# A change to a kernel

A Trainium2 kernel in raw Bass. Each change is traced through the code before it is run; then its result is given, and at the end why.

## The inputs

From the reference program:

~~~python
kernel_name = 'mk_flamingo_gated_d2_seqx_r8_b98d10'
~~~

The reference program's inputs, by name, type and shape:

~~~text
x: float32 [32, 128, 128]
ctx_1024: float32 [32, 128, 128]
g_xattn: float32 [2]
g_ffn: float32 [2]
L0_xattn_Wq: float32 [128, 128]
L0_xattn_bq: float32 [128]
L0_xattn_Wk: float32 [128, 128]
L0_xattn_bk: float32 [128]
L0_xattn_Wv: float32 [128, 128]
L0_xattn_bv: float32 [128]
L0_xattn_Wo: float32 [128, 128]
L0_xattn_bo: float32 [128]
L0_ffn_ln_scale: float32 [128]
L0_ffn_ln_bias: float32 [128]
L0_ffn_attn_w: float32 [128, 128]
L0_ffn_attn_b: float32 [128]
L0_ffn_gate_w: float32 [8, 128]
L0_ffn_w1: float32 [8, 128, 512]
L0_ffn_b1: float32 [8, 512]
L0_ffn_w2: float32 [8, 512, 128]
L0_ffn_b2: float32 [8, 128]
L0_ffn_next_w: float32 [128, 128]
L0_ffn_next_b: float32 [128]
L1_xattn_Wq: float32 [128, 1024]
L1_xattn_Wk: float32 [128, 1024]
L1_xattn_Wv: float32 [128, 1024]
L1_xattn_Wo: float32 [1024, 128]
L1_xattn_bo: float32 [128]
L1_ffn_router_w: float32 [8, 128]
L1_ffn_gate_w: float32 [8, 352, 128]
L1_ffn_up_w: float32 [8, 352, 128]
L1_ffn_down_w: float32 [8, 128, 352]
~~~

## The kernel

This version passes the check below. Parts that the changes do not touch are left out, as marked.

~~~python
from contextlib import ExitStack
import numpy as np
import concourse.bass as bass
from concourse import mybir
ALU = mybir.AluOpType
ACT = mybir.ActivationFunctionType
F32 = mybir.dt.float32
F16 = mybir.dt.float16
BF16 = mybir.dt.bfloat16
I32 = mybir.dt.int32
AX = mybir.AxisListType
P = 128
B = 32
PAIRS = B // 2
H = 16
# ... lines 16 to 32 left out
SPLIT_STEP = SPLIT // (SPLIT_TO - SPLIT_FROM)
ROW = P + 4
def both_products(nc, out, pairs, start=True, stop=True):
    last = None
    for n, (lhsT, rhs) in enumerate(pairs):
        last = nc.tensor.matmul(out, lhsT, rhs, start=start and n == 0, stop=stop and n == len(pairs) - 1,
                                skip_group_check=True)
# ... lines 40 to 42 left out
def prepare(nc, ctx, normed, raw, A, k):
    def sb(name, shape, dt=F32):
        return ctx.enter_context(nc.sbuf_tensor(name, shape, dt))
# ... lines 46 to 51 left out
    k.tg = sb("tg", [P, 4])
# ... lines 53 to 68 left out
    k.M_hi, k.M_lo = k.M[:, 0], k.M[:, 1]
# ... lines 70 to 81 left out
    k.rows_cleared = ctx.enter_context(nc.semaphore("rows_cleared"))
    k.x_landed = ctx.enter_context(nc.semaphore("x_landed"))
    k.ffn0_landed = ctx.enter_context(nc.semaphore("ffn0_landed"))
    k.norms = Norms(nc, normed, k)
    k.pick_strip = k.norms.shared[:, 1, 1].rearrange("p u n -> p (u n)").bitcast(BF16).rearrange("p (j n) -> p j n", j=4)
    k.w_raw = raw.enter_context(nc.sbuf_tensor("w_raw", [P, SPLIT], F32))
    k.wvT = raw.enter_context(nc.sbuf_tensor("wvT", [P, H // 2, P], F32))
    k.wo1 = raw.enter_context(nc.sbuf_tensor("wo1", [P, H // 2, P], F32))
    k.norms.xn = k.w_raw[:, 0:8 * P].rearrange("p (w s u n) -> p w s u n", w=2, s=2, u=2)
    k.late_landed = ctx.enter_context(nc.semaphore("late_landed"))
    k.folded = ctx.enter_context(nc.semaphore("folded"))
    k.M_hi_ready = ctx.enter_context(nc.semaphore("M_hi_ready"))
    k.M_lo_ready = ctx.enter_context(nc.semaphore("M_lo_ready"))
    k.split_landed = ctx.enter_context(nc.semaphore("split_landed"))
    k.first_rows = [ctx.enter_context(nc.semaphore("first_rows_" + name)) for name in ("0", "1", "2")]
    k.second_rows = ctx.enter_context(nc.semaphore("second_rows"))
    k.rows_landed = [ctx.enter_context(nc.semaphore("rows_landed_" + name)) for name in ("even", "odd")]
    k.down_landed = ctx.enter_context(nc.semaphore("down_landed"))
    with ExitStack() as tmp:
        def tb(name, shape, dt=F32):
            return tmp.enter_context(nc.sbuf_tensor(name, shape, dt))
        def sem(name):
            return tmp.enter_context(nc.semaphore(name))
# ... lines 105 to 109 left out
        banks = [tmp.enter_context(nc.psum_tensor(f"setup_bank{n}", [P, 512], F32)) for n in range(7)]
        names = "small_landed g_landed tg_ready zeroed const_ready moved_ready split_hi numbered centred".split()
        small_landed, g_landed, tg_ready, zeroed, const_ready, moved_ready, split_hi, numbered, centred = map(sem, names)
        with nc.Block() as block:
# ... lines 114 to 131 left out
            def _(pool):
# ... lines 133 to 143 left out
                for half in range(2):
                    nc.gpsimd.affine_select(out=k.pick_half[:, :, :], in_=k.pick_half[:, :, :], compare_op=ALU.not_equal,
                                            fill=1.0, base=-HD1 * half, pattern=[[-1, H // 2], [0, P]], channel_multiplier=1)\
                        .then_inc(const_ready, 1)
                    pool.wait_ge(const_ready, 7 + half)
# ... lines 149 to 155 left out
            def _(act):
                act.wait_ge(g_landed, 32)
                nc.scalar.activation(k.tg[:, :], k.gates[:, :], ACT.Tanh).then_inc(tg_ready, 1)
            @block.tensor
            def _(pe):
                pe.wait_ge(const_ready, 2)
                pe.wait_ge(small_landed, 16 * 7)
                for n in range(6):
                    nc.tensor.transpose(banks[n][:, 0:P], small[:, n, :], k.ident[:, :]).then_inc(moved_ready, 1)
                pe.wait_ge(centred, 3)
                nc.tensor.transpose(banks[6][:, 0:E], router_c[:, :], k.ident[0:E, 0:E]).then_inc(moved_ready, 1)
            @block.vector
            def _(dve):
# ... lines 169 to 185 left out
                for n in range(3):
                    dve.wait_ge(moved_ready, n + 1)
                    nc.vector.tensor_copy(k.w0T_hi[:, n, :], banks[n][:, 0:P]).then_inc(split_hi, 1)
                for n in range(3):
                    dve.wait_ge(split_hi, n + 1)
                    nc.vector.tensor_tensor(k.w0T_lo[:, n, :], banks[n][:, 0:P], k.w0T_hi[:, n, :], ALU.subtract).then_inc(split_hi, 1)
                dve.wait_ge(moved_ready, 7)
                dve.wait_ge(tg_ready, 1)
                nc.vector.tensor_scalar(k.wo0[:, :], banks[3][:, 0:P], k.tg[:, 0:1], None, ALU.mult).then_inc(split_hi, 1)
                nc.vector.tensor_copy(k.attn_wT[:, :], banks[4][:, 0:P]).then_inc(split_hi, 1)
                nc.vector.tensor_copy(k.next_wT[:, :], banks[5][:, 0:P]).then_inc(split_hi, 1)
                nc.vector.tensor_copy(k.routerT[:, :], banks[6][:, 0:E]).then_inc(split_hi, 1)
                dve.wait_ge(split_hi, 10)
                dve.wait_ge(zeroed, 9)
def keep_awake(nc, k, bank, count):
    for n in range(count):
        nc.tensor.matmul(bank[:, :], k.pick_half[:, 0, :], k.pick_half[:, 0:4, :].rearrange("p h n -> p (h n)"), start=True, stop=True)
# ... lines 203 to 206 left out
LOADS = 4
FIRST_LOADS = 16 * (2 + 5)
TOKEN_LOADS = 16 * 2 * (LOADS - 1)
def load_tokens(sp, A, k, n, landed):
    some = slice(n * (B // LOADS), (n + 1) * (B // LOADS))
    sp.dma_start(k.x_sb[:, some, 0:P], A["x"][some].rearrange("b t d -> t b d")).then_inc(landed, 16)
    sp.dma_start(k.ctx_sb[:, some, :], A["ctx_1024"][:, some]).then_inc(landed, 16)
def load_weights(nc, sp, A, k):
# ... lines 215 to 219 left out
    for t, name in ((k.wvT, "L1_xattn_Wv"), (k.wo1, "L1_xattn_Wo")):
# ... lines 221 to 238 left out
def load_rows(nc, sp, k, i, landed, before=None):
# ... lines 240 to 247 left out
class Norms:
    def __init__(self, nc, ctx, k):
        def sb(name, shape):
            return ctx.enter_context(nc.sbuf_tensor("n_" + name, shape, F32))
        def sem(name):
            return ctx.enter_context(nc.semaphore("n_" + name))
        self.nc, self.k = nc, k
        self.carrier = sb("carrier", [P, 3])
        self.half = sb("half", [P, 2, 2])
# ... lines 257 to 261 left out
        self.primed, self.bn_done, self.stats_ready, self.var_ready, self.rstd_ready, self.ready = map(
            sem, "primed bn_done stats_ready var_ready rstd_ready ready".split())
    def x(self, n):
        return self.k.x_sb[:, bass.ds(n, 1), 0:P].rearrange("p a n -> p (a n)")
    def prime(self):
        nc = self.nc
        nc.vector.memset(self.half[:, :, :], -0.5).then_inc(self.primed, 1)
        nc.vector.memset(self.carrier[:, 0:2], 0.0).then_inc(self.primed, 1)
    def statistics(self, dve, g, w, wait=True):
        nc = self.nc
        for u in range(2):
            nc.vector.bn_stats(self.bn[:, u, :], self.x(2 * g + u)).then_inc(self.bn_done, 1)
        alone(nc, dve, self.carrier, self.bn_done, 2 * g + 2)
        for u in range(2):
            nc.vector.bn_aggr(self.stats[:, w, u, :], self.bn[:, u, :]).then_inc(self.stats_ready, 1)
        dve.wait_ge(self.stats_ready, 2 * g + 2)
        if wait:
            dve.wait_ge(self.rstd_ready, g - 1)
        nc.vector.tensor_scalar(self.var[:, w, 0, :], self.stats[:, w, :, 1], EPS, None, ALU.add).then_inc(self.var_ready, 1)
        nc.vector.tensor_scalar(self.var[:, w, 1, :], self.stats[:, w, :, 1], 1.0 + EPS, EPS * EPS, ALU.mult, ALU.add).then_inc(self.var_ready, 1)
    def deviations(self, pool, g, w, wait=True):
        pool.wait_ge(self.var_ready, 2 * g + 2)
        if wait:
            pool.wait_ge(self.ready, 4 * (g - 1))
        self.nc.gpsimd.tensor_tensor(self.rstd[:, w, :, :], self.var[:, w, :, :], self.half[:, :, :], ALU.pow).then_inc(self.rstd_ready, 1)
# ... lines 287 to 299 left out
def first_attention(nc, A, k):
# ... lines 301 to 304 left out
    with ExitStack() as ctx:
        def sb(name, shape, dt=F32):
            return ctx.enter_context(nc.sbuf_tensor("l0_" + name, shape, dt))
        def sem(name):
            return ctx.enter_context(nc.semaphore("l0_" + name))
# ... lines 310 to 314 left out
        xn = k.norms.shared[:, 0]
        bias_row = sb("bias_row", [P, P])
        T_hi = sb("T_hi", [P, P], F16)
        T_lo = sb("T_lo", [P, P], F16)
        qk_hi = sb("qk_hi", [P, 2, 2, P], F16)
        qk_lo = sb("qk_lo", [P, 2, 2, P], F16)
        stack = sb("stack", [P, DEEP, 2, 4, P], F16)
        V = sb("V", [P, 2, H, G])
        neg_max = k.norms.shared[:, 1, 0]
        neg_maxT = sb("neg_maxT", [P, P], BF16)
        probs = (k.downT[:, 0:2].rearrange("p c e n -> p (c e n)").rearrange("p (r n) -> p r n", r=R),
                 k.M[:, :, :, :].rearrange("p a h n -> p (a h n)").bitcast(F32).rearrange("p (r n) -> p r n", r=R))
# ... lines 327 to 335 stand in the diff
        (primed, bn_done, stats_ready, norm_step, xn_ready, cT_hi_ready, cT_ready, bias_added, T_moved, T_hi_ready, T_lo_ready, qk_done, qk_hi_ready,
         qk_lo_ready, v_done, V_ready, q_stacked, k_stacked, stack_q, stack_k, scored, max_ready, maxT_moved, maxT_ready, shifted,
         exp_done, pv_done, sums_ready, sums_moved, inv_ready, heads_ready, heads_moved, headsT_ready, projected, x_done, tokens_landed, w_hi_ready) = map(sem, names)
        def row(t, n):
            return t[:, bass.ds(n, 1), 0:P].rearrange("p a n -> p (a n)")
        def every_step(engine, step):
            for n in range(FIRST, DEEP * LOOP[0]):
                step(n, n, lambda ahead, n=n: 0 <= n + ahead < B)
            with engine.Fori(*LOOP) as i:
                for s in range(DEEP):
# ... lines 346 to 358 stand in the diff
                for n in range(1, LOADS):
                    load_tokens(sp, A, k, n, tokens_landed)
                k.ffn0_total = load_weights(nc, sp, A, k)
                for e in range(E):
                    sp.dma_start(k.expert_rows[e * REGION:(e + 1) * REGION, :].rearrange("(j p) w -> p j w", p=P),
                                 k.empty_row[:, :].rearrange("p (a w) -> p a w", a=1).broadcast_to([P, REGION // P, ROW])).then_inc(k.rows_cleared, 16)
            @block.vector
            def _(dve):
                nc.vector.memset(taker[:, :], 0.0).then_inc(primed, 1)
                nc.vector.memset(work[:, :, 2:3], -0.5).then_inc(primed, 1)
                nc.vector.memset(carrier[:, 0:2], 0.0).then_inc(primed, 1)
                nc.vector.memset(work[:, :, 3:4], EPS).then_inc(primed, 1)
# ... lines 371 to 373 left out
                nc.vector.tensor_scalar(bias_row[:, :], k.bo[:, 0, :], k.tg[:, 0:1], None, ALU.mult).then_inc(primed, 1)
                dve.wait_ge(primed, 7)
                def statistics(n, s):
                    if s == B // LOADS:
                        dve.wait_ge(tokens_landed, TOKEN_LOADS)
                    if s >= 2:
                        dve.wait_ge(xn_ready, n - 1)
                    nc.vector.bn_stats(bn[:, s % 2, :], row(k.x_sb, n)).then_inc(bn_done, 1)
                    alone(nc, dve, carrier, bn_done, n + 1)
                    nc.vector.bn_aggr(stats[:, s % 2, :], bn[:, s % 2, :]).then_inc(stats_ready, 1)
                def transposed_lo(n):
                    dve.wait_ge(T_hi_ready, n + 1)
                    nc.vector.tensor_tensor(T_lo[:, :], front_bank[:, 0:P], T_hi[:, :], ALU.subtract).then_inc(T_lo_ready, 1)
                def projected_lo(n, s):
                    dve.wait_ge(qk_hi_ready, 2 * n + 2)
                    for m in range(2):
                        nc.vector.scalar_tensor_tensor(out=qk_lo[:, s % 2, m, :], in0=front_bank[:, (2 + m) * P:(3 + m) * P],
                                                       scalar=k.bias0[:, m:m + 1], in1=qk_hi[:, s % 2, m, :],
                                                       op0=ALU.add, op1=ALU.subtract).then_inc(qk_lo_ready, 1)
                def values(n, s, beside):
# ... lines 394 to 396 left out
                    nc.vector.tensor_tensor(V[:, s % 2, :, 0:D0], front_bank[:, P:2 * P].rearrange("p (h d) -> p h d", h=H),
                                            k.bv0[:, :].rearrange("p (h d) -> p h d", h=H), ALU.add).then_inc(V_ready, 1)
                def maxima(n, s, r):
                    dve.wait_ge(scored, 2 * n + r // 2 + 1)
                    nc.vector.tensor_reduce(neg_max[:, s % 2, G * r:G * r + 4], a_bank[r % 2][:, :].rearrange("p (j n) -> p j n", j=4),
                                            AX.X, ALU.max, negate=True).then_inc(max_ready, 1)
                def maxima_out(n):
                    dve.wait_ge(maxT_moved, n + 1)
                    nc.vector.tensor_copy(neg_maxT[:, :], misc_bank[:, 0:P]).then_inc(maxT_ready, 1)
                def divide(n):
                    O = sum_bank[:, :].rearrange("p (h g) -> p h g", g=G)
# ... lines 408 to 413 left out
                def heads_transposed(n):
                    dve.wait_ge(heads_moved, n + 1)
                    nc.vector.tensor_copy(headsT[:, :], misc_bank[:, P:2 * P]).then_inc(headsT_ready, 1)
                def add_to_x(n):
                    dve.wait_ge(projected, n + 1)
                    dve.wait_ge(bias_added, n + 1)
                    nc.vector.tensor_tensor(row(k.x_sb, n), misc_bank[:, 2 * P:3 * P], row(k.x_sb, n), ALU.add).then_inc(x_done, 1)
                def step(n, s, live):
# ... lines 422 to 431 left out
                    if live(-2):
                        divide(n - 2)
                    if live(1):
                        maxima(n + 1, s + 1, 2)
                    if live(0):
                        values(n, s, live(3))
                    if live(3):
                        projected_lo(n + 3, s + 3)
                    if live(1):
                        maxima(n + 1, s + 1, 3)
                    if live(-2):
                        heads_transposed(n - 2)
# ... lines 444 to 462 stand in the diff
                def step(n, s, live):
                    if not live(5):
                        return
                    b, w = n + 5, (s + 5) % 2
                    pool.wait_ge(stats_ready, b + 1)
                    if s + 5 >= 2:
                        pool.wait_ge(T_moved, b - 1)
                    normalise(nc, pool, stats[:, w, :], row(k.x_sb, b), xn[:, w, 0, :], work[:, w, :], norm_step, 3 * b).then_inc(xn_ready, 1)
                    nc.gpsimd.tensor_copy(row(k.cT_hi, b), row(k.ctx_sb, b)).then_inc(cT_hi_ready, 1)
                    pool.wait_ge(cT_hi_ready, b + 1)
                    nc.gpsimd.tensor_tensor(row(k.cT_lo, b), row(k.ctx_sb, b), row(k.cT_hi, b), ALU.subtract).then_inc(cT_ready, 1)
                    pool.wait_ge(xn_ready, b + 1)
                    nc.gpsimd.tensor_tensor(taker[:, 1:2], taker[:, 0:1], taker[:, 0:1], ALU.add)
                    nc.gpsimd.tensor_tensor(row(k.x_sb, b), row(k.x_sb, b), bias_row[:, :], ALU.add).then_inc(bias_added, 1)
                def split(c):
                    some = bass.ds(c * SPLIT_STEP, SPLIT_STEP)
                    nc.gpsimd.tensor_copy(k.w_hi[:, some], k.w_raw[:, some]).then_inc(w_hi_ready, 1)
                    pool.wait_ge(w_hi_ready, c + 1)
                    nc.gpsimd.tensor_tensor(k.w_lo[:, some], k.w_raw[:, some], k.w_hi[:, some], ALU.subtract)
                for n in range(FIRST, SPLIT_FROM):
                    step(n, n, lambda ahead, n=n: 0 <= n + ahead < B)
                pool.wait_ge(k.split_landed, 16 * 4)
                with pool.Fori(SPLIT_FROM // DEEP, SPLIT_TO // DEEP) as i:
                    for s in range(DEEP):
# ... lines 487 to 494 stand in the diff
                nc.scalar.activation(carrier[:, 2:3], carrier[:, 0:1], ACT.Exp).then_inc(exp_done, R)
                act.wait_ge(k.x_landed, FIRST_LOADS)
                def transposed_hi(n):
                    act.wait_ge(T_moved, n + 1)
                    nc.scalar.activation(T_hi[:, :], front_bank[:, 0:P], ACT.Copy).then_inc(T_hi_ready, 1)
                def projected_hi(n, s):
                    act.wait_ge(qk_done, n + 1)
                    for m in range(2):
                        nc.scalar.activation(qk_hi[:, s % 2, m, :], front_bank[:, (2 + m) * P:(3 + m) * P], ACT.Identity,
                                             bias=k.bias0[:, m:m + 1]).then_inc(qk_hi_ready, 1)
                def stacked(n, s, m, done, ready):
                    act.wait_ge(done, n + 1)
                    nc.scalar.activation(stack[:, s % DEEP, m].rearrange("p j n -> p (j n)"), stack_bank[:, :], ACT.Copy).then_inc(ready, 1)
                def exponentials(n, s, r):
                    act.wait_ge(shifted, 2 * n + r // 2 + 1)
                    nc.scalar.activation(probs[s % 2][:, r, :], b_bank[r % 2][:, :], ACT.Exp, scale=float(D0) ** -0.5).then_inc(exp_done, 1)
                def sums_out(n):
                    act.wait_ge(pv_done, n + 1)
                    nc.scalar.activation(sums[:, :], sum_bank[:, :], ACT.Copy).then_inc(sums_ready, 1)
# ... lines 514 to 517 left out
                    if live(2):
                        stacked(n + 2, s + 2, 0, q_stacked, stack_q)
                    if live(3):
                        projected_hi(n + 3, s + 3)
                    if live(0):
                        for r in (0, 1):
                            exponentials(n, s, r)
                    if live(2):
                        stacked(n + 2, s + 2, 1, k_stacked, stack_k)
                    if live(-1):
                        sums_out(n - 1)
                    if live(4):
                        transposed_hi(n + 4)
# ... lines 531 to 537 stand in the diff
                def transpose(n, s):
                    pe.wait_ge(xn_ready, n + 1)
                    if s >= 1:
                        pe.wait_ge(qk_lo_ready, 2 * n)
                    if s >= 4:
                        pe.wait_ge(V_ready, n - 3)
                    nc.tensor.transpose(front_bank[:, 0:P], xn[:, s % 2, 0, :], k.ident[:, :]).then_inc(T_moved, 1)
                def project(n, beside):
                    if not beside:
                        pe.wait_ge(T_lo_ready, n + 1)
                    pe.wait_ge(cT_ready, n + 1)
                    for m, (hi, lo) in enumerate(((T_hi[:, :], T_lo[:, :]), (row(k.cT_hi, n), row(k.cT_lo, n)))):
                        last = both_products(nc, front_bank[:, (2 + m) * P:(3 + m) * P],
                                             [(v[:, m, :], t) for v, t in ((k.w0T_hi, hi), (k.w0T_lo, hi), (k.w0T_hi, lo))])
                    last.then_inc(qk_done, 1)
                def project_values(n, s, beside):
# ... lines 554 to 558 left out
                    last = both_products(nc, front_bank[:, P:2 * P], [(row(t, n), v[:, 2, :]) for v, t in
                                                                      ((k.w0T_hi, k.cT_hi), (k.w0T_lo, k.cT_hi), (k.w0T_hi, k.cT_lo))])
                    last.then_inc(v_done, 1)
                def stack_up(n, s, m, done):
# ... lines 563 to 566 left out
                    for j in range(4):
                        sel = [k.stack_sel[:, 2 * m + part, 4 * j:4 * j + 4].rearrange("p h c d -> p (h c d)") for part in range(2)]
                        last = both_products(nc, stack_bank[:, j * P:j * P + P], [(sel[0], qk_hi[:, s % 2, m, :]), (sel[1], qk_lo[:, s % 2, m, :])])
                    last.then_inc(done, 1)
                def score_by_query(n, s, unit):
# ... lines 572 to 575 left out
                    for j in range(4):
                        for r in (2 * unit, 2 * unit + 1):
                            rows = slice(G * r, G * r + G)
                            last = nc.tensor.matmul(a_bank[r % 2][:, j * P:j * P + P], stack[rows, s % DEEP, 0, j, :], stack[rows, s % DEEP, 1, j, :],
                                                    start=True, stop=True, tile_position=(G * r, 0))
                    last.then_inc(scored, 1)
                def transpose_maxima(n, s, beside):
# ... lines 583 to 586 left out
                    nc.tensor.transpose(misc_bank[:, 0:P], neg_max[:, s % 2, :], k.ident[:, :]).then_inc(maxT_moved, 1)
                def score_by_key(n, s, unit):
# ... lines 589 to 591 left out
                    for j in range(4):
                        for r in (2 * unit, 2 * unit + 1):
                            rows = slice(G * r, G * r + G)
                            nc.tensor.matmul(b_bank[r % 2][:, j * P:j * P + P], k.pick_strip[rows, j, :], neg_maxT[rows, :],
                                             start=j == 0, stop=False, tile_position=(G * r, 0), skip_group_check=True)
                    for j in range(4):
                        for r in (2 * unit, 2 * unit + 1):
                            rows = slice(G * r, G * r + G)
                            last = nc.tensor.matmul(b_bank[r % 2][:, j * P:j * P + P], stack[rows, s % DEEP, 1, j, :], stack[rows, s % DEEP, 0, j, :],
                                                    start=False, stop=j == 3, tile_position=(G * r, 0), skip_group_check=True)
                    last.then_inc(shifted, 1)
                def weigh(n, s, beside):
# ... lines 604 to 606 left out
                    for j in range(4):
                        for r in range(R):
                            last = nc.tensor.matmul(sum_bank[G * r:G * r + G, j * P:j * P + P], V[:, s % 2, 4 * j + r, :],
                                                    probs[s % 2][:, r, j * P:j * P + P], start=True, stop=True, tile_position=(0, G * r))
                    last.then_inc(pv_done, 1)
                def transpose_sums(n):
                    pe.wait_ge(sums_ready, n + 1)
                    for j in range(4):
                        last = nc.tensor.transpose(sum_bank[:, j * P:j * P + P], sums[:, j * P:j * P + P], k.ident[:, :])
                    last.then_inc(sums_moved, 1)
                def transpose_heads(n, s, beside):
                    pe.wait_ge(heads_ready, n + 1)
                    if not beside and s >= 1:
                        pe.wait_ge(x_done, n)
                    nc.tensor.transpose(misc_bank[:, P:2 * P], heads_out[:, :], k.ident[:, :]).then_inc(heads_moved, 1)
                def project_heads(n):
                    pe.wait_ge(headsT_ready, n + 1)
                    nc.tensor.matmul(misc_bank[:, 2 * P:3 * P], headsT[:, :], k.wo0[:, :], start=True, stop=True).then_inc(projected, 1)
                def fold(u):
# ... lines 626 to 632 stand in the diff
                    if live(1):
                        score_by_query(n + 1, s + 1, 0)
                    if live(-1):
                        score_by_key(n - 1, s - 1, 1)
                    if live(0):
                        transpose_maxima(n, s, live(1))
                    if live(-2):
                        transpose_sums(n - 2)
                    if isinstance(n, int) and n == B:
                        pe.wait_ge(k.late_landed, 16 * 2)
                        fold(0)
                    if isinstance(n, int) and n == B + 1:
# ... lines 645 to 665 left out
                for n in range(WARM_UP):
                    nc.tensor.matmul(sum_bank[:, :], k.pick_half[:, 0, :], k.pick_half[:, 0:4, :].rearrange("p h n -> p (h n)"),
                                     start=True, stop=True)
                every_step(pe, step)
def first_ffn(nc, A, k, norms):
    with ExitStack() as ctx:
        def sb(name, shape, dt=F32):
            return ctx.enter_context(nc.sbuf_tensor("f0_" + name, shape, dt))
        def sem(name):
            return ctx.enter_context(nc.semaphore("f0_" + name))
        unit = sb("unit", [P, 3])
        znT = sb("znT", [P, 2, 2, 2 * P])
        xaT = sb("xaT", [P, 2 * P])
# ... lines 679 to 687 stand in the diff
         hid_done, hid_ready, eo_done, eo_ready, next_done, outT_ready, back_done, x_done) = map(sem, names)
        with nc.Block() as block:
            @block.sync
            def _(sp):
                for c, (c0, rows) in enumerate(CHUNKS):
                    sp.dma_start(k.downT[0:rows, c, :, :].rearrange("p e n -> p (e n)"), A["L1_ffn_down_w"][c0:c0 + rows, :]).then_inc(k.down_landed, 16)
            @block.vector
            def _(dve):
                nc.vector.memset(unit[:, 0:1], 0.0).then_inc(primed, 1)
                nc.vector.memset(unit[:, 2:3], 0.0).then_inc(x_done, 2)
                dve.wait_ge(k.ffn0_landed, k.ffn0_total)
                def transposed(g, w):
                    dve.wait_ge(T_moved, g + 1)
                    nc.vector.tensor_copy(znT[:, w, 0, :], t_bank[:, 0:2 * P]).then_inc(T_ready, 1)
                    nc.vector.tensor_scalar(znT[:, w, 1, :], t_bank[:, 2 * P:4 * P], k.ffn_cols[:, 0:1], k.ffn_cols[:, 1:2],
                                            ALU.mult, ALU.add).then_inc(T_ready, 1)
                def attended(g, w):
                    dve.wait_ge(T_ready, 2 * g + 1)
                    dve.wait_ge(attn_done, g + 1)
                    nc.vector.scalar_tensor_tensor(out=xaT[:, :], in0=attn_bank[:, 0:2 * P], scalar=k.ffn_cols[:, 2:3],
                                                   in1=znT[:, w, 0, :], op0=ALU.add, op1=ALU.add).then_inc(xa_ready, 1)
                def add_to_x(g):
                    dve.wait_ge(back_done, g + 1)
# ... lines 711 to 722 stand in the diff
                        attended(g + 1, w)
                        transposed(g + 2, 1 - w)
                        norms.normalised(dve, g + 3, w)
                        norms.statistics(dve, g + 4, 1 - w)
# ... lines 727 to 734 stand in the diff
            @block.scalar
            def _(act):
                act.wait_ge(primed, 1)
                nc.scalar.activation(unit[:, 1:2], unit[:, 0:1], ACT.Gelu)
                act.wait_ge(k.ffn0_landed, k.ffn0_total)
                def hidden(g, e):
                    for c in range(H0):
                        act.wait_ge(hid_done, H0 * g + c + 1)
                        nc.scalar.activation(hid[:, c, :], hid_bank[c][:, 0:2 * P], ACT.Gelu, bias=k.b1[:, e, c:c + 1])\
                            .then_inc(hid_ready, 1)
                hidden(0, 0)
                with act.Fori(0, 2) as m:
                    for e in range(E):
                        g = m * E + e
                        act.wait_ge(eo_done, g + 1)
                        nc.scalar.activation(eoT[:, :], eo_bank[:, 0:2 * P], ACT.Identity, bias=k.b2[:, e:e + 1]).then_inc(eo_ready, 1)
                        act.wait_ge(next_done, g + 1)
                        nc.scalar.activation(outT[:, :], next_bank[:, 0:2 * P], ACT.Gelu, bias=k.ffn_cols[:, 3:4]).then_inc(outT_ready, 1)
                        hidden(g + 1, (e + 1) % E)
            @block.tensor
            def _(pe):
                pe.wait_ge(k.ffn0_landed, k.ffn0_total)
                def transpose(g, w):
                    pe.wait_ge(norms.ready, 4 * g + 4)
                    for s in range(2):
                        for u in range(2):
                            last = nc.tensor.transpose(t_bank[:, (2 * s + u) * P:(2 * s + u + 1) * P], norms.xn[:, w, s, u, :], k.ident[:, :])
                    last.then_inc(T_moved, 1)
                def attend(g, w, back=True):
# ... lines 764 to 766 left out
                    nc.tensor.matmul(attn_bank[:, 0:2 * P], k.attn_wT[:, :], znT[:, w, 1, :], start=True, stop=True).then_inc(attn_done, 1)
                def first_product(g, e):
                    pe.wait_ge(xa_ready, g + 1)
                    for c in range(H0):
                        nc.tensor.matmul(hid_bank[c][:, 0:2 * P], k.w1[:, e, c * P:c * P + P], xaT[:, :],
# ... lines 772 to 776 left out
                with pe.Fori(0, 2) as m:
                    for e in range(E):
                        g = m * E + e
                        for c in range(H0):
                            pe.wait_ge(hid_ready, H0 * g + c + 1)
                            last = nc.tensor.matmul(eo_bank[:, 0:2 * P], k.w2[:, e, c, :], hid[:, c, :], start=c == 0, stop=c == H0 - 1)
# ... lines 783 to 786 left out
                        nc.tensor.matmul(next_bank[:, 0:2 * P], k.next_wT[:, :], eoT[:, :], start=True, stop=True).then_inc(next_done, 1)
                        first_product(g + 1, (e + 1) % E)
                        pe.wait_ge(outT_ready, g + 1)
                        for u in range(2):
                            last = nc.tensor.transpose(attn_bank[:, (2 + u) * P:(3 + u) * P], outT[:, u * P:u * P + P], k.ident[:, :])
                        last.then_inc(back_done, 1)
def second_attention(nc, k):
    Q = 4
    with ExitStack() as ctx:
        def sb(name, shape, dt=F32):
            return ctx.enter_context(nc.sbuf_tensor("l1_" + name, shape, dt))
        def sem(name):
            return ctx.enter_context(nc.semaphore("l1_" + name))
# ... lines 800 to 825 left out
        before = sb("before", [P, P], BF16)
# ... lines 827 to 846 left out
        tz_bank, qk_bank = (ctx.enter_context(nc.psum_tensor(f"l1_{name}", [P, 512], F32)) for name in ("tz", "qk_bank"))
        a_bank, b_bank, pv_bank = (
            [ctx.enter_context(nc.psum_tensor(f"l1_{name}{n}", [P, 512], F32)) for n in range(2)]
# ... lines 850 to 862 left out
        with nc.Block() as block:
# ... lines 864 to 871 left out
            def _(dve):
                def statistics(n, w):
                    nc.vector.bn_stats(bn[:, w, :], row(k.x_sb, n)).then_inc(bn_done, 1)
                    alone(nc, dve, carrier, bn_done, n + 1)
                    nc.vector.bn_aggr(stats[:, w, :], bn[:, w, :]).then_inc(stats_ready, 1)
# ... lines 877 to 880 left out
                statistics(0, 0)
                statistics(1, 1)
                nc.vector.memset(neg_max[:, :], 0.0).then_inc(primed, 1)
                nc.vector.memset(Z[:, :, :, P:P + 1], 1.0).then_inc(primed, 1)
                nc.vector.tensor_scalar(bias_row[:, :], k.bo[:, 1, :], k.tg[:, 1:2], None, ALU.mult).then_inc(primed, 1)
# ... lines 886 to 892 left out
                def maxima(n, u):
                    dve.wait_ge(scored, 2 * n + u + 1)
                    for half in range(2):
                        at = HD1 * half + Q * u
                        nc.vector.tensor_reduce(neg_max[:, at:at + Q], a_bank[half][:, :].rearrange("p (t n) -> p t n", t=Q),
                                                AX.X, ALU.max, negate=True).then_inc(max_ready, 1)
                def maxima_out(n):
                    dve.wait_ge(maxT_moved, n + 1)
                    nc.vector.tensor_copy(neg_maxT[:, :], a_bank[0][:, 0:P]).then_inc(maxT_ready, 1)
# ... lines 902 to 978 left out
                def step(n, u, route=None, first=False):
# ... lines 980 to 988 left out
                    statistics(n + 2, u)
# ... lines 990 to 1135 left out
            def _(act):
# ... lines 1137 to 1149 left out
                def exponentials(n, u, half):
                    act.wait_ge(shifted, 2 * n + u + 1)
                    at = 2 * Q * u + Q * half
                    nc.scalar.activation(probs[:, at:at + Q, :].rearrange("p h n -> p (h n)"), b_bank[half][:, :], ACT.Exp,
                                         scale=float(HD1) ** -0.5).then_inc(exp_done, 1)
# ... lines 1155 to 1167 left out
                with act.Fori(0, PAIRS) as i:
                    for u in range(2):
# ... lines 1170 to 1181 left out
                        for half in range(2):
                            exponentials(n, 1, half)
# ... lines 1184 to 1193 left out
            def _(pe):
                pe.wait_ge(primed, 6)
                def transpose(n, w, wait=True):
                    pe.wait_ge(xn_ready, n + 1)
                    if wait:
                        pe.wait_ge(Z_ready, Q * n - Q + 2)
                    nc.tensor.transpose(tz_bank[:, 0:P], xn[:, w, :], k.ident[:, :]).then_inc(T_moved, 1)
                def project(n, m, u, wait=True):
                    if u == 0:
                        pe.wait_ge(T_lo_ready, n + 1)
                    if wait:
# ... lines 1205 to 1210 left out
                def project_context(n, w, q):
# ... lines 1212 to 1215 left out
                    last = both_products(nc, tz_bank[:, :],
                                         [(row(c, n), m[:, Q * q:Q * q + Q, :].rearrange("p h n -> p (h n)"))
                                          for c, m in ((k.cT_hi, k.M_hi), (k.cT_hi, k.M_lo), (k.cT_lo, k.M_hi))])
                    last.then_inc(z_done, 1)
                def score_by_query(n, w, u, wait=True):
# ... lines 1221 to 1223 left out
                    elif wait:
                        pe.wait_ge(maxT_ready, n)
                    for t in range(Q):
                        for half, some in enumerate(HALVES):
                            last = nc.tensor.matmul(a_bank[half][:, t * P:t * P + P], qk_hi[some, w, 0, Q * u + t, :],
                                                    qk_hi[some, w, 1, Q * u + t, :], start=True, stop=True,
                                                    tile_position=(HD1 * half, 0))
                    last.then_inc(scored, 1)
                def transpose_maxima(n):
                    pe.wait_ge(max_ready, 4 * n + 4)
                    nc.tensor.transpose(a_bank[0][:, 0:P], neg_max[:, :], k.ident[:, :]).then_inc(maxT_moved, 1)
                def score_by_key(n, w, u):
# ... lines 1236 to 1239 left out
                    for t in range(Q):
                        for half, some in enumerate(HALVES):
                            nc.tensor.matmul(b_bank[half][:, t * P:t * P + P], k.pick_half[some, Q * u + t, :], neg_maxT[some, :],
                                             start=t == 0, stop=False, tile_position=(HD1 * half, 0), skip_group_check=True)
                    for key, query in ((qk_hi, qk_hi), (qk_lo, qk_hi), (qk_hi, qk_lo)):
                        for t in range(Q):
                            for half, some in enumerate(HALVES):
                                last = nc.tensor.matmul(b_bank[half][:, t * P:t * P + P], key[some, w, 1, Q * u + t, :], query[some, w, 0, Q * u + t, :],
                                                        start=False, stop=query is qk_lo and t == Q - 1, tile_position=(HD1 * half, 0), skip_group_check=True)
# ... lines 1249 to 1277 left out
                transpose(0, 0, wait=False)
                for u in range(2):
                    for m in range(2):
                        project(0, m, u, wait=u or m)
# ... lines 1282 to 1285 left out
                        last = both_products(nc, tz_bank[:, :],
                                             [(row(c, 0), v[:, Q * (2 * u + m):Q * (2 * u + m) + Q, :].rearrange("p h n -> p (h n)"))
                                              for c, v in ((k.cT_hi, k.M_hi), (k.cT_hi, k.M_lo), (k.cT_lo, k.M_hi))])
                        last.then_inc(z_done, 1)
                    score_by_query(0, 0, u, wait=False)
                pe.wait_ge(Z_ready, Q)
                transpose(1, 1, wait=False)
# ... lines 1293 to 1329 left out
                keep_awake(nc, k, b_bank[0], 10)
# ... lines 1331 to 1333 left out
                keep_awake(nc, k, b_bank[0], 2)
                route_logits(PAIRS - 1)
                keep_awake(nc, k, b_bank[0], 5)
                route_ranks(PAIRS - 1)
                keep_awake(nc, k, b_bank[0], 4)
                pe.wait_ge(slots_ready, PAIRS)
                keep_awake(nc, k, b_bank[0], 15)
                pe.wait_ge(ends_ready, 5)
                pe.wait_ge(scattered, 16 * B)
                keep_awake(nc, k, b_bank[0], 12)
def second_ffn(nc, k, out):
# ... lines 1345 to 1348 left out
    with ExitStack() as ctx:
        def sb(name, shape, dt=F32):
            return ctx.enter_context(nc.sbuf_tensor("f1_" + name, shape, dt))
        def sem(name):
            return ctx.enter_context(nc.semaphore("f1_" + name))
# ... lines 1354 to 1360 left out
        half = sb("half", [P, U])
# ... lines 1362 to 1372 left out
        t_bank, out_bank, *bank = [ctx.enter_context(nc.psum_tensor(f"f1_bank{n}", [P, 512], F32)) for n in range(8)]
        gate_bank, up_bank, hT_bank = bank[0:2], bank[2:4], bank[4:6]
        first_bank = (t_bank, *hT_bank)
# ... lines 1376 to 1392 left out
        with nc.Block() as block:
# ... lines 1394 to 1402 left out
            def _(dve):
                nc.vector.memset(carrier[:, 0:2], 0.0).then_inc(primed, 1)
                nc.vector.memset(half[:, :], -0.5).then_inc(primed, 1)
# ... lines 1406 to 1416 left out
                def variances(i, p, wait=True):
# ... lines 1418 to 1421 left out
                    if wait:
# ... lines 1423 to 1433 left out
                def transposed_lo(i, p):
                    dve.wait_ge(T_hi_ready, U * i + U)
                    nc.vector.tensor_tensor(T_lo[:, p, :], t_bank[:, 0:U * P], T_hi[:, p, :], ALU.subtract).then_inc(T_lo_ready, U)
# ... lines 1437 to 1443 left out
                def results(i, v, half_i, p):
# ... lines 1445 to 1449 left out
                    nc.vector.scalar_tensor_tensor(out=result[:, p, v, :], in0=out_bank[:, 0:P], scalar=k.tg[:, 3:4],
# ... lines 1451 to 1473 left out
                variances(1, 1, wait=False)
# ... lines 1475 to 1479 left out
            def _(pool):
# ... lines 1481 to 1483 left out
                def deviation(i, p, wait=True):
                    pool.wait_ge(var_ready, 2 * U * (i + 1))
                    if wait:
                        pool.wait_ge(hn_ready, U * (i - 1))
                    nc.gpsimd.tensor_tensor(rstd[:, p, :], var[:, p, :], half[:, :], ALU.pow).then_inc(rstd_done, U)
                    pool.wait_ge(rstd_done, U * (i + 1))
                    nc.gpsimd.tensor_tensor(shift[:, p, :], neg_mean[:, p, :], rstd[:, p, :], ALU.mult).then_inc(rstd_ready, U)
                def first_deviation(v):
                    pool.wait_ge(var_ready, 2 * v + 2)
                    nc.gpsimd.tensor_tensor(rstd[:, 0, v:v + 1], var[:, 0, v:v + 1], half[:, v:v + 1], ALU.pow).then_inc(rstd_done, 1)
# ... lines 1494 to 1510 left out
                deviation(1, 1, wait=False)
# ... lines 1512 to 1515 left out
            def _(act):
                act.wait_ge(primed, 2)
                nc.scalar.activation(carrier[:, 2:3], carrier[:, 0:1], ACT.Silu)
                def normalised(i, v, p):
                    act.wait_ge(rstd_ready, U * i + v + 1)
                    nc.scalar.activation(hn[:, v, :], row(U * i + v), ACT.Identity, bias=shift[:, p, v:v + 1],
                                         scale=rstd[:, p, v:v + 1]).then_inc(hn_ready, 1)
                def transposed_hi(i, p):
                    act.wait_ge(T_moved, U * i + U)
                    nc.scalar.activation(T_hi[:, p, :], t_bank[:, 0:U * P], ACT.Copy).then_inc(T_hi_ready, U)
# ... lines 1526 to 1556 left out
            def _(pe):
# ... lines 1558 to 1561 left out
                def transpose(i):
                    pe.wait_ge(hn_ready, U * i + U)
                    for v in range(U):
                        last = nc.tensor.transpose(t_bank[:, v * P:v * P + P], hn[:, v, :], k.ident[:, :])
# ... lines 1566 to 1569 left out
                def first_products(i, v, p, e, need):
# ... lines 1571 to 1574 left out
                    for hi, lo, bank, done in ((k.gate_hi, k.gate_lo, gate_bank, gate_done), (k.up_hi, k.up_lo, up_bank, up_done)):
                        weights = [t[:, bass.ds(e, 1), :].rearrange("p a n -> p (a n)") for t in (hi, lo)]
                        both_products(nc, bank[w][:, 0:I1], [(T[0], weights[0]), (T[0], weights[1]), (T[1], weights[0])]).then_inc(done, 1)
# ... lines 1578 to 1606 left out
                        if v == 2 and begins:
                            transpose(i + 1)
                pe.wait_ge(k.down_landed, 16 * len(CHUNKS))
                keep_awake(nc, k, out_bank, 4)
                pe.wait_ge(var_ready, 2)
                keep_awake(nc, k, out_bank, 5)
                pe.wait_ge(zeroed, 2)
                for v in range(U):
                    first_transpose(v)
                    keep_awake(nc, k, out_bank, 1)
                every_step(pe, step)
def build(nc, A, out):
# ... lines 1619 to 1626 stand in the diff
        second_ffn(nc, k, out.rearrange("b t d -> (b t) d"))
_NAMES = ['x', 'ctx_1024', 'g_xattn', 'g_ffn', 'L0_xattn_Wq', 'L0_xattn_bq', 'L0_xattn_Wk', 'L0_xattn_bk', 'L0_xattn_Wv',
          'L0_xattn_bv', 'L0_xattn_Wo', 'L0_xattn_bo', 'L0_ffn_ln_scale', 'L0_ffn_ln_bias', 'L0_ffn_attn_w', 'L0_ffn_attn_b',
          'L0_ffn_w1', 'L0_ffn_b1', 'L0_ffn_w2', 'L0_ffn_b2', 'L0_ffn_next_w', 'L0_ffn_next_b', 'L1_xattn_Wq', 'L1_xattn_Wk',
          'L1_xattn_Wv', 'L1_xattn_Wo', 'L1_xattn_bo', 'L1_ffn_router_w', 'L1_ffn_gate_w', 'L1_ffn_up_w', 'L1_ffn_down_w']
def kernel(**inputs):
    import concourse.bacc as bacc
    from concourse.bass_utils import run_bass_kernel_spmd
    nc = bacc.Bacc("TRN2", target_bir_lowering=False, num_devices=1)
    arrays, A = {}, {}
    laid_out = {"ctx_1024": lambda a: a.transpose(2, 0, 1),
                "L1_xattn_Wv": lambda a: a.T,
# ... lines 1639 to 1650 left out
~~~

## The check

Each version is built for the chip and then run in the instruction-level simulator with its race detector on. The run must end, and the outputs must be finite and agree with the reference within bounds. A version can fail by a data race, a semaphore race, a deadlock, NaN or inf, wrong values, a read of memory that it has not written, or a refusal by the build. The simulator fills memory that was never written with NaN and refuses most reads of bytes that still belong to an earlier tile.

## Change 1, to the kernel above

~~~diff
--- before.py
+++ after.py
@@ -327,9 +327,9 @@
         sums = k.downT[:, 2].rearrange("p e n -> p (e n)")[:, 0:4 * P]
         inv = sb("inv", [P, H])
         heads_out, headsT = (k.norms.shared[:, 0, w, 1, :] for w in range(2))
-        a_bank, b_bank = ([ctx.enter_context(nc.psum_tensor(f"l0_{name}{n}", [P, 512], F32)) for n in range(2)] for name in ("a", "b"))
-        front_bank, stack_bank, misc_bank, sum_bank = (
-            ctx.enter_context(nc.psum_tensor(f"l0_{name}", [P, 512], F32)) for name in ("front", "stack_bank", "misc", "sum_bank"))
+        *a_bank, stack_bank, front_bank = k.fold_bank
+        b_bank = [ctx.enter_context(nc.psum_tensor(f"l0_b{n}", [P, 512], F32)) for n in range(2)]
+        misc_bank, sum_bank = (ctx.enter_context(nc.psum_tensor(f"l0_{name}", [P, 512], F32)) for name in ("misc", "sum_bank"))
         names = ("primed bn_done stats_ready norm_step xn_ready cT_hi_ready cT_ready bias_added T_moved T_hi_ready T_lo_ready qk_done qk_hi_ready "
                  "qk_lo_ready v_done V_ready q_stacked k_stacked stack_q stack_k scored max_ready maxT_moved maxT_ready shifted "
                  "exp_done pv_done sums_ready sums_moved inv_ready heads_ready heads_moved headsT_ready projected x_done tokens_landed w_hi_ready").split()
@@ -346,13 +346,13 @@
                     step(DEEP * i + s, DEEP * LOOP[0] + s, lambda ahead: True)
             for n in range(DEEP * LOOP[1], LAST):
                 step(n, n, lambda ahead, n=n: 0 <= n + ahead < B)
-        fold_bank = (*a_bank, stack_bank, front_bank)
         def there(n):
             return slice(4 * n, 4 * n + 4)
         def folded_lo(dve, n):
             dve.wait_ge(k.M_hi_ready, n + 1)
-            nc.vector.scalar_tensor_tensor(out=k.M_lo[:, there(n), :], in0=fold_bank[n][:, :].rearrange("p (h n) -> p h n", h=4), scalar=k.tg[:, 1:2],
+            nc.vector.scalar_tensor_tensor(out=k.M_lo[:, there(n), :], in0=k.fold_bank[n][:, :].rearrange("p (h n) -> p h n", h=4), scalar=k.tg[:, 1:2],
                                            in1=k.M_hi[:, there(n), :], op0=ALU.mult, op1=ALU.subtract).then_inc(k.M_lo_ready, 1)
+        k.folded_lo = folded_lo
         with nc.Block() as block:
             @block.sync
             def _(sp):
@@ -444,19 +444,18 @@
                     if live(5):
                         statistics(n + 5, s + 5)
                     if isinstance(n, int):
+                        if n == 0:
+                            k.norms.prime()
                         if n in (B - 4, B - 3):
+                            dve.wait_ge(k.norms.primed, 2)
                             k.norms.statistics(dve, n - B + 4, n - B + 4, wait=False)
                         if n in (B - 2, B - 1):
                             k.norms.normalised(dve, n - B + 2, n - B + 2)
-                        if n == B + 1:
-                            folded_lo(dve, 0)
-                        if n == B + 2:
-                            folded_lo(dve, 1)
-                k.norms.prime()
-                dve.wait_ge(k.norms.primed, 2)
+                        if n in (B - 1, B):
+                            k.norms.statistics(dve, n - B + 3, (n - B + 3) % 2)
+                        if n > B:
+                            k.folded_lo(dve, n - B - 1)
                 every_step(dve, step)
-                for n in range(2, 4):
-                    folded_lo(dve, n)
             @block.gpsimd
             def _(pool):
                 pool.wait_ge(primed, 7)
@@ -487,8 +486,8 @@
                         step(DEEP * i + s, DEEP + s, lambda ahead: True)
                         split(DEEP * i + s - SPLIT_FROM)
                 pool.wait_ge(k.norms.primed, 2)
-                for g in range(2):
-                    k.norms.deviations(pool, g, g, wait=False)
+                for g in range(4):
+                    k.norms.deviations(pool, g, g % 2, wait=g > 1)
             @block.scalar
             def _(act):
                 act.wait_ge(primed, 4)
@@ -531,7 +530,7 @@
                 every_step(act, step)
                 for n in range(4):
                     act.wait_ge(k.folded, n // 2 + 1)
-                    nc.scalar.activation(k.M_hi[:, there(n), :], fold_bank[n][:, :].rearrange("p (h n) -> p h n", h=4), ACT.Identity, scale=k.tg[:, 1:2])\
+                    nc.scalar.activation(k.M_hi[:, there(n), :], k.fold_bank[n][:, :].rearrange("p (h n) -> p h n", h=4), ACT.Identity, scale=k.tg[:, 1:2])\
                         .then_inc(k.M_hi_ready, 1)
             @block.tensor
             def _(pe):
@@ -626,7 +625,7 @@
                     for t in range(4):
                         for half in range(2):
                             some = slice(HD1 * half, HD1 * half + HD1)
-                            last = nc.tensor.matmul(fold_bank[2 * u + half][:, t * P:t * P + P], k.wvT[some, 4 * u + t, :], k.wo1[some, 4 * u + t, :],
+                            last = nc.tensor.matmul(k.fold_bank[2 * u + half][:, t * P:t * P + P], k.wvT[some, 4 * u + t, :], k.wo1[some, 4 * u + t, :],
                                                     start=True, stop=True, tile_position=(HD1 * half, 0))
                     last.then_inc(k.folded, 1)
                 def step(n, s, live):
@@ -679,9 +678,8 @@
         hid = sb("hid", [P, H0, 2 * P])
         eoT = sb("eoT", [P, 2 * P])
         outT = sb("outT", [P, 2 * P])
-        bank = [ctx.enter_context(nc.psum_tensor(f"f0_bank{n}", [P, 512], F32)) for n in range(8)]
-        t_bank, attn_bank, eo_bank, next_bank = bank[2], bank[3], bank[6], bank[7]
-        hid_bank = (bank[0], bank[1], bank[4], bank[5])
+        t_bank, attn_bank, eo_bank, next_bank = (ctx.enter_context(nc.psum_tensor(f"f0_bank{n}", [P, 512], F32)) for n in range(4))
+        hid_bank = k.fold_bank
         names = ("primed T_moved T_ready attn_done xa_ready "
                  "hid_done hid_ready eo_done eo_ready next_done outT_ready back_done x_done").split()
         (primed, T_moved, T_ready, attn_done, xa_ready,
@@ -711,12 +709,12 @@
                     for u in range(2):
                         nc.vector.scalar_tensor_tensor(out=norms.x(2 * g + u), in0=attn_bank[:, (2 + u) * P:(3 + u) * P], scalar=k.tg[:, 2:3],
                                                        in1=norms.x(2 * g + u), op0=ALU.mult, op1=ALU.add).then_inc(x_done, 1)
-                norms.statistics(dve, 2, 0)
+                k.folded_lo(dve, 2)
                 transposed(0, 0)
+                k.folded_lo(dve, 3)
                 attended(0, 0)
                 transposed(1, 1)
                 norms.normalised(dve, 2, 0)
-                norms.statistics(dve, 3, 1)
                 with dve.Fori(0, 2) as m:
                     for e in range(E):
                         g, w = m * E + e, 1 - e % 2
@@ -727,8 +725,6 @@
                         add_to_x(g)
             @block.gpsimd
             def _(pool):
-                norms.deviations(pool, 2, 0)
-                norms.deviations(pool, 3, 1)
                 with pool.Fori(0, 2) as m:
                     for e in range(E):
                         norms.deviations(pool, m * E + e + 4, e % 2)
@@ -1619,8 +1615,9 @@
     with ExitStack() as ctx:
         k = Setup()
         with ExitStack() as normed:
-            with ExitStack() as raw:
+            with ExitStack() as raw, ExitStack() as banks:
                 prepare(nc, ctx, normed, raw, A, k)
+                k.fold_bank = [banks.enter_context(nc.psum_tensor(f"fold_bank{n}", [P, 512], F32)) for n in range(4)]
                 first_attention(nc, A, k)
                 first_ffn(nc, A, k, k.norms)
         second_attention(nc, k)
~~~

### Trace

1. The hunks in order.
   - `a_bank`, `stack_bank` and `front_bank` become views of `k.fold_bank`; b, misc and sum keep their own PSUM tensors.
   - The local `fold_bank` goes, and `folded_lo` is stored as `k.folded_lo`.
   - DVE in the first attention: `prime()` moves to n == 0 and its wait to B-4 and B-3. Statistics 2 and 3 are added at B-1 and B. `folded_lo` runs for n > B, and the two calls after the steps go.
   - Pool runs `deviations` for g = 0..3 there.
   - The ACT and PE folds use the new name.
   - In `first_ffn`, four PSUM tensors replace eight, and `hid_bank = k.fold_bank`.
   - DVE there gains `folded_lo` 2 and 3 and loses statistics 2 and 3; Pool loses deviations 2 and 3.
   - `build` allocates four banks after `prepare`.

2. Does PSUM fit? The seven `setup_bank` tensors belong to `tmp`, closed inside `prepare`. The first attention holds 4 fold + 2 b + misc + sum = 8 banks of 2 KiB, which is exactly 8. `first_ffn` holds 4 + 4 = 8. The `banks` stack closes before `second_attention`. It fits.

3. Does the unpacking keep the mapping? `*a_bank, stack_bank, front_bank` gives a_bank = [0, 1], stack = 2, front = 3. The old tuple was `(*a_bank, stack_bank, front_bank)`. Four columns of 128 fp32 fill one bank, as before. `hid_bank[c]` is indexed by c over H0; the old tuple had four entries and so has the new list.

4. Is `prime()` certain to be issued? It needs a Python int n == 0. `every_step` runs ints from FIRST to DEEP*LOOP[0], then a hardware loop whose `live` is always True. That loop executes `divide(n - 2)`, which is meaningful only for n >= 2, so n = 0 falls in the prologue. The two memsets raise `primed` to 2. DVE waits for 2 at n = B-4, before `alone` uses the carrier; Pool waits for 2 before reading `half`. The writes are ordered before both readers.

5. Statistics, by numbers. At B-4 and B-3, g = 0, 1 with w = 0, 1 bring `var_ready` to 4 and `stats_ready` to 4. At B-2 and B-1 come normalised 0 and 1. Then at B-1, g = (B-1)-B+3 = 2-> w 0; at B, g = 3, w 1. g = 2 waits `bn_done` 6, `stats_ready` 6, `rstd_ready` 1; g = 3 waits 8, 8 and 2. The increments on those counters give 6 and 8, since each g adds two.
   Is `var[:, 0]` overwritten while Pool reads it? `rstd_ready` >= 1 means `deviations(0)` completed, and >= 2 covers `var[:, 1]`. `stats[:, 0]` was last read by normalised 0, earlier on the same DVE queue; the Trainium skill states that queue is strict FIFO, so the wait for `bn_done` 6, raised by `bn_stats` issued after normalised 0, covers that read. `bn` was last read by `bn_aggr`, whose `stats_ready` was waited on.

6. Are rows x 4 to 7 final by then? Statistics 2 and 3 read rows 4..7. Their bias addition and `add_to_x` belong to steps a little after 4..7, about twenty steps earlier. PE waits `x_done` before a later head transpose where `not beside and s >= 1` holds, and DVE waits on those transposes through `heads_moved`; where that wait is issued, the writes are ordered by semaphore as well. Rows 8 and up are untouched.

7. Pool deviations. g = 0 and 1 skip the wait. g = 2 waits `var_ready` 6 and `ready` 4, i.e. normalised 0 finished reading `rstd[:, 0]`; g = 3 waits 8 and 8. PE's `4 * g + 4` confirms four increments per g. A cycle? The statistics on DVE need `rstd_ready` 1 at B-1 and 2 at B, both from deviations 0 and 1, which need only statistics done at B-4 and B-3. Pool's g = 2 needs normalised 0 at B-2, already issued; g = 3 needs normalised 1, issued before statistics 2. No loop of waits forms. The body of `normalised` is left out; it used only g and w there before, too, and the interleaving it meets is new only in that statistics 3 precedes normalised 2, which uses the other w half.

8. The hand-over into `first_ffn`. normalised 2 (w 0) needs the third `rstd_ready`, given by Pool in the earlier block. In the loop's first trip g = 0, w = 1: normalised(3, 1), then statistics(4, 0), waiting `rstd_ready` 3. Pool's first trip is `deviations(4, 0)` with `ready` >= 12, after normalised 2. Trip g = 1: normalised(4, 0), statistics(5, 1) with `rstd_ready` 4. The last trip, g = 2E-1, uses statistics 2E+3 and Pool's `m * E + e + 4` = 2E+3. The series stays contiguous with nothing repeated.

9. `folded_lo` coverage. The old branches were n == B+1 and B+2; LAST is left out. With LAST = B+3 the new form gives indices 0 and 1 at the same places as before, and `first_ffn` gives 2 and 3, so `M_lo_ready` still reaches 4. The wait on ACT at B+1 stands where it stood, so no new cycle at that point. The `M_hi` half of the M buffer is written on ACT for all four n before the first block ends, and `k.M_hi_ready` >= 3 and 4 are met.

10. Does a bank hazard arise from the delayed reads? DVE order in `first_ffn` is `folded_lo(2)` on bank 2, `transposed(0, 0)` on `t_bank`, `folded_lo(3)` on bank 3, then `attended(0, 0)`, which raises `xa_ready` to 1. PE's `first_product` opens with `pe.wait_ge(xa_ready, g + 1)` before writing `hid_bank[0..3]`. Both reads precede `attended` on a FIFO engine whose later operation starts after the pipe empties, so they are finished. The PE transposes and `attend` use `t_bank` and `attn_bank`, separate tensors. ACT's `hidden(0, 0)` reads `hid_bank[0]` only after `hid_done`, later still. PE lines 772 to 776 are left out; the printed part shows no other use of the hidden banks before that wait.

11. Is the M memory free while DVE writes `M_lo` late? `probs[1]` aliases k.M, but exponentials and `weigh` belong to the previous block. `first_ffn`'s DMA writes `downT`, disjoint from M. `wvT`, `wo1` and `xn` over `w_raw` are not inputs of `folded_lo`; it reads the fold bank, `k.tg` and `M_hi`, all alive. Consumers of `M_lo` sit in `second_attention`.

12. Operand legality: the moved `scalar_tensor_tensor` has one PSUM tensor input and one SBUF input with a [P, 1] scalar, as the skill's PSUM page permits. No new kind of operand appears.

13. Weighing: no printed line leaves an access unordered, a count short or a bank overcommitted. The riskiest new access is DVE's read of fold banks 2 and 3 inside `first_ffn`, against PE's first hidden product; `pe.wait_ge(xa_ready, g + 1)` closes it. The remaining doubt lies in the omitted lines of `normalised` and in LAST. The forecast is that the version passes.

Verdict before the run: it passes the check (chance of passing: 88 in 100).

### Result

The version passed the check. It also gave the right result on a Trainium2 chip.

## Why change 1 passed

A near version read memory that it had not written, or went out of bounds:

~~~text
RuntimeError: Attempt to read data for psum tensor f0_bank5 (id: 21) accessed memory that's potentially conflicting with
  - l0_stack_bank (line 332, 
~~~

From that version to this one (the hunks that bear on the fault; 2 others are left out):

~~~diff
--- before.py
+++ after.py
@@ -328,7 +328,7 @@
         inv = sb("inv", [P, H])
         heads_out, headsT = (k.norms.shared[:, 0, w, 1, :] for w in range(2))
-        a_bank, b_bank = ([ctx.enter_context(nc.psum_tensor(f"l0_{name}{n}", [P, 512], F32)) for n in range(2)] for name in ("a", "b"))
-        front_bank, stack_bank, misc_bank, sum_bank = (
-            ctx.enter_context(nc.psum_tensor(f"l0_{name}", [P, 512], F32)) for name in ("front", "stack_bank", "misc", "sum_bank"))
+        *a_bank, stack_bank, front_bank = k.fold_bank
+        b_bank = [ctx.enter_context(nc.psum_tensor(f"l0_b{n}", [P, 512], F32)) for n in range(2)]
+        misc_bank, sum_bank = (ctx.enter_context(nc.psum_tensor(f"l0_{name}", [P, 512], F32)) for name in ("misc", "sum_bank"))
         names = ("primed bn_done stats_ready norm_step xn_ready cT_hi_ready cT_ready bias_added T_moved T_hi_ready T_lo_ready qk_done qk_hi_ready "
                  "qk_lo_ready v_done V_ready q_stacked k_stacked stack_q stack_k scored max_ready maxT_moved maxT_ready shifted "
@@ -347,10 +347,9 @@
             for n in range(DEEP * LOOP[1], LAST):
                 step(n, n, lambda ahead, n=n: 0 <= n + ahead < B)
-        fold_bank = (*a_bank, stack_bank, front_bank)
         def there(n):
             return slice(4 * n, 4 * n + 4)
-        def folded_lo(dve, n, bank=fold_bank):
+        def folded_lo(dve, n):
             dve.wait_ge(k.M_hi_ready, n + 1)
-            nc.vector.scalar_tensor_tensor(out=k.M_lo[:, there(n), :], in0=bank[n][:, :].rearrange("p (h n) -> p h n", h=4), scalar=k.tg[:, 1:2],
+            nc.vector.scalar_tensor_tensor(out=k.M_lo[:, there(n), :], in0=k.fold_bank[n][:, :].rearrange("p (h n) -> p h n", h=4), scalar=k.tg[:, 1:2],
                                            in1=k.M_hi[:, there(n), :], op0=ALU.mult, op1=ALU.subtract).then_inc(k.M_lo_ready, 1)
         k.folded_lo = folded_lo
@@ -680,8 +679,6 @@
         eoT = sb("eoT", [P, 2 * P])
         outT = sb("outT", [P, 2 * P])
-        bank = [ctx.enter_context(nc.psum_tensor(f"f0_bank{n}", [P, 512], F32)) for n in range(8)]
-        t_bank, attn_bank, eo_bank, next_bank = bank[2], bank[3], bank[6], bank[7]
-        hid_bank = (bank[0], bank[1], bank[4], bank[5])
-        fold_bank = (bank[0], bank[1], bank[5], bank[4])
+        t_bank, attn_bank, eo_bank, next_bank = (ctx.enter_context(nc.psum_tensor(f"f0_bank{n}", [P, 512], F32)) for n in range(4))
+        hid_bank = k.fold_bank
         names = ("primed T_moved T_ready attn_done xa_ready "
                  "hid_done hid_ready eo_done eo_ready next_done outT_ready back_done x_done").split()
@@ -713,7 +710,7 @@
                         nc.vector.scalar_tensor_tensor(out=norms.x(2 * g + u), in0=attn_bank[:, (2 + u) * P:(3 + u) * P], scalar=k.tg[:, 2:3],
                                                        in1=norms.x(2 * g + u), op0=ALU.mult, op1=ALU.add).then_inc(x_done, 1)
-                k.folded_lo(dve, 2, fold_bank)
+                k.folded_lo(dve, 2)
                 transposed(0, 0)
-                k.folded_lo(dve, 3, fold_bank)
+                k.folded_lo(dve, 3)
                 attended(0, 0)
                 transposed(1, 1)
@@ -1619,6 +1616,7 @@
         k = Setup()
         with ExitStack() as normed:
-            with ExitStack() as raw:
+            with ExitStack() as raw, ExitStack() as banks:
                 prepare(nc, ctx, normed, raw, A, k)
+                k.fold_bank = [banks.enter_context(nc.psum_tensor(f"fold_bank{n}", [P, 512], F32)) for n in range(4)]
                 first_attention(nc, A, k)
                 first_ffn(nc, A, k, k.norms)
~~~

The delicate place is the read of fold products 2 and 3 after the first attention's block has ended. `k.folded_lo(dve, 2)` and `k.folded_lo(dve, 3)` now run in `first_ffn`, while PE's `fold` wrote those banks in `first_attention`. What keeps them readable is the allocation in `build`: `k.fold_bank = [banks.enter_context(...)]`, made before both functions and closed after them. Writer and reader then use one tensor, and `hid_bank = k.fold_bank` takes the banks over without a new tensor.

The near version closed the `l0_` tensors and allocated eight `f0_bank` tensors. Its `fold_bank = (bank[0], bank[1], bank[5], bank[4])` makes index 2 `f0_bank5`. The message says that a read of `f0_bank5` conflicts with `l0_stack_bank`, which was index 2 of the old `(*a_bank, stack_bank, front_bank)`. The read is likely `k.folded_lo(dve, 2, fold_bank)`. The rule comes from the check: most reads of bytes that still belong to an earlier tile are refused under another. What that version would give on a chip is not run.

Reuse of the banks is held by `pe.wait_ge(xa_ready, g + 1)`: `attended(0, 0)`, which raises it, is issued after both `folded_lo` calls on DVE.

The trace in hindsight. The forecast was right. Steps 2 and 10 decided it, with step 11's "all alive": the banks outlive both functions and the first hidden product waits for `xa_ready`. The trace did not ask what a fresh name for the same bank would do, which is the fault of the near version.

Step 10 is false in "whose later operation starts after the pipe empties": the Trainium skill's VectorE page adds that a next op that is not held starts earlier, and says the DRAIN is no data-visibility fence.

Step 6 is false in placing the bias addition "a little after 4..7": Pool sets `b = n + 5`, so the bias of rows 4 to 7 is added at steps -1 to 2, before the steps of those numbers; it is still long before B-1.

Step 4 inferred where n = 0 runs, step 5 guessed what the left-out `normalised` reads, step 6 relied on a conditional `x_done` wait whose argument is left out, and step 9 assumed LAST = B+3. The pass shows no fault from these in the check, without printing the values.

To carry over. When a read of a PSUM result moves into a later function, check that the tensor that was written is the one still open at the read; a read of that result through a new tensor over the same bank is refused by this checker even if the bytes would match.
